# A change to a kernel

A Trainium2 kernel in raw Bass. Each change is traced through the code before it is run; then its result is given, and at the end why.

## The inputs

The reference program's inputs, by name, type and shape:

~~~text
x: float32 [128, 32, 512]
cond_512: float32 [128, 64]
L0_cond_weights: float32 [4, 32, 32, 3]
L0_cond_biases: float32 [4, 32]
L0_cond_mod_w: float32 [4, 32, 64]
L0_cond_mod_b: float32 [4, 32]
L0_ffn_w_gate_up: float32 [2752, 512]
L0_ffn_w_down: float32 [512, 1376]
L1_cond_weights: float32 [4, 32, 32, 3]
L1_cond_biases: float32 [4, 32]
L1_cond_mod_w: float32 [4, 32, 64]
L1_cond_mod_b: float32 [4, 32]
L1_ffn_up: float32 [16, 32, 128]
L1_ffn_down: float32 [16, 128, 32]
L1_ffn_perm: int32 [512]
~~~

## The kernel

This version passes the check below. Parts that the changes do not touch are left out, as marked.

~~~python
from contextlib import ExitStack
import numpy as np
import concourse.bass as bass
from concourse import mybir
F32 = mybir.dt.float32
F32R = mybir.dt.float32r
I32 = mybir.dt.int32
ALU = mybir.AluOpType
ACT = mybir.ActivationFunctionType
BATCH, CH, LEN = 128, 32, 512
P = 128
J = 4
NBLK = LEN // J
STYLE = 64
KT = 3
LAYERS = 4
SCALE = float(1.0 / np.sqrt(CH * KT ** 2))
EPS = 1e-8
BLUR = [0.125, 0.375, 0.375, 0.125]
TB = 16
TOK = TB * CH
TURNS = BATCH // TB
GB = 4
GROUPS = BATCH // GB
SUBS = TB // GB
HB = TB // 2
HN = HB * CH
INNER = NBLK - 2
TQ, TL, TU = 5, 7, 9
WINDOWS = 3 * J
FF = 1376
FCH = [(c, min(P, FF - c)) for c in range(0, FF, P)]
NF = len(FCH)
HEADS, HM = 16, 128
HPQ = P // CH
SEG = 3
NX, N1, NY, NZ, NV, NVB = 12, 10, 17, 14, 12, 9
A0, A1, A2, A3, D3, D1, S2, S3 = range(8)
NTAB = 8
def compose_coefficients():
    kb = np.convolve(np.array(BLUR), np.array(BLUR)) * 2.0
    c = np.zeros((TQ, KT, TL), np.float32)
    for q in range(TQ):
        for k in range(KT):
            for la in range(TL):
                at = 2 * (la - 3) + 4 + k - q
                if 0 <= at < len(kb):
                    c[q, k, la] = kb[at]
    return c
class Sems:
    def __init__(self, ctx, nc, L):
        def sem(name):
            return ctx.enter_context(nc.semaphore(f"{name}_{L}"))
# ... lines 54 to 71 left out
        self.conv_ready = sem("conv_ready")
# ... lines 73 to 80 left out
        self.out_ready = sem("out_ready")
# ... lines 82 to 98 left out
            self.y_ready = sem("y_ready")
OUT0 = 1
E_DMAS = J * J
STEPS = 6
STEP_SQ, STEP_SUMS, STEP_TAB, STEP_A4 = 11, 12, 25, 26
STEP_LIFT = 36
STEP_STYLED = 47
# ... lines 106 to 111 left out
        self.before = vec_before
# ... lines 113 to 126 left out
def build(nc, d, out):
    x1_dram = nc.dram_tensor("x1_scratch", [BATCH, CH, J, NBLK], F32, kind="Internal").ap()
    x_of = [d["x0"], x1_dram]
    y_of = [x1_dram, out]
    a4_dram = [nc.dram_tensor(f"a4_rows_{L}", [BATCH, CH], F32, kind="Internal").ap() for L in range(2)]
    edge_dram = [nc.dram_tensor(f"edge_rows_{L}", [2 * SEG, J, GROUPS, GB, CH], F32, kind="Internal").ap()
                 for L in range(2)]
    MM = nc.tensor.matmul
    V = nc.vector
    with ExitStack() as top:
        def sb(name, shape, dt=F32, c=top):
            return c.enter_context(nc.sbuf_tensor(name, shape, dt))
        bank = [top.enter_context(nc.psum_tensor(f"bank{i}", [P, 512], F32)) for i in range(8)]
        sems = [Sems(top, nc, L) for L in range(2)]
        zeroed = top.enter_context(nc.semaphore("zeroed"))
        pick_in = top.enter_context(nc.semaphore("pick_in"))
        zeros_ready = top.enter_context(nc.semaphore("zeros_ready"))
        pick_ready = top.enter_context(nc.semaphore("pick_ready"))
# ... lines 145 to 163 left out
        rows = sb("rows", [2 * SEG, SUBS, 512], F32R)
        pick = sb("pick", [2 * SEG, P], F32R)
# ... lines 166 to 181 left out
        def by_layer(v):
            return v.rearrange("p (l n) -> p l n", l=LAYERS)
# ... lines 184 to 191 left out
            def __init__(self, eng, vec):
                self.eng, self.vec, self.done = eng, vec, 0
            def __call__(self, ins):
                self.done += 1
                ins.then_inc(self.vec, 1)
                self.eng.wait_ge(self.vec, self.done)
            def at(self, step):
                assert self.done == step, (self.done, step)
        def load_styles(sp, L):
            S = sems[L]
            for dst, src in ((cond, d["cond"]), (modw, d["modw"][L]), (wio, d["wio"][L]),
                             (modb[:], d["modb"][L])):
                sp.dma_start(dst, src).then_inc(S.style_in, 16)
        def load_lifts(sp, L):
            S = sems[L]
            for dst, src in ((w2r[:], d["w2r"][L]), (coef[:], d["coef"]), (w4[:], d["w4"][L]),
                             (bias[:], d["bias"][L]), (ident[:], d["ident"]), (lift1, d["lift1"][L]),
                             (lift3a[:], d["lift3a"][L]), (lift3b[:], d["lift3b"][L])):
                sp.dma_start(dst, src).then_inc(S.lift_in, 16)
        N_STYLE, N_LIFT = 4, 8
        def load_a4(q, L, t):
            q.dma_start(a4[:], a4_dram[L].rearrange("b o -> (b o)")[bass.ds(t * TOK, TOK)]
                        .partition_broadcast(KT * CH)).then_inc(sems[L].a4_in, 16)
        def spread(sp, L, hh):
            for g in range(J):
                tiles = 3 if g == 0 else 2
                for j in range(J):
                    sp.dma_start(taps_e[CH * j:CH * (j + 1), g + j:g + j + J * (tiles - 1) + 1:J,
                                        hh * HN:(hh + 1) * HN],
                                 h3[CH * g:CH * (g + 1), 0:tiles, :]).then_inc(sems[L].e_in[hh], 16)
        def style_products(pe, L, b):
            pe.wait_ge(sems[L].style_in, 16 * N_STYLE)
            for l in range(LAYERS):
                last = MM(b[:, l * BATCH:(l + 1) * BATCH], modw[:, l, :], cond, start=True, stop=True)
            last.then_inc(sems[L].prods, 1)
        def style_sums(pe, L, b):
            pe.wait_ge(sems[L].vec, STEP_SQ)
            for l in range(LAYERS):
                last = MM(b[:, l * BATCH:(l + 1) * BATCH], wsq[:, l, :, :].rearrange("p r o -> p (r o)"),
                          sq[:, l, :], start=True, stop=True)
            last.then_inc(sems[L].prods, 1)
        def style_flip(pe, L, b):
            pe.wait_ge(sems[L].vec, STEP_TAB)
            pe.wait_ge(sems[L].lift_in, 16 * N_LIFT)
            nc.tensor.transpose(b[:, 0:CH], tab2[0:CH, 0, :], ident[0:CH, 0:CH]).then_inc(sems[L].prods, 1)
        def style_root(act, L):
            act.wait_ge(sems[L].vec, STEP_SUMS)
            nc.scalar.activation(dj, va, ACT.Sqrt).then_inc(sems[L].roots, 1)
        def style_factors_1(dve, L, link, b):
            S = sems[L]
# ... lines 242 to 254 left out
        def style_factors_2(dve, L, link, b):
            S = sems[L]
# ... lines 257 to 270 left out
        def style_factors_3(dve, L, link, b):
            S = sems[L]
# ... lines 273 to 287 left out
        def style_factors_4(dve, L, link):
            for r in range(GB):
                q = slice(CH * r, CH * (r + 1))
                link(V.tensor_copy(tg[q, 0:D3, :], tab[q, :, r::GB]))
                link(V.tensor_copy(tg[q, D3:NTAB, :], tab2[q, :, r::GB]))
            for n, f in enumerate((D1, S2, S3)):
                link(V.tensor_scalar(bt[:, n, :], tg[:, f, :], bias[:, n:n + 1], None, ALU.mult))
        def step(pe, L, t, n, banks):
            S = sems[L]
            a, b = banks
            hh, st = divmod(n, 3)
            if n > 0:
                pe.wait_ge(S.kept, STEPS * t + n)
            if st == 0:
                pe.wait_ge(S.seed, 4 * t + 2 * (hh + 1))
                MM(a[:, 0:HN], lift1[:, 0:P], r0, start=True, stop=True)
                last = MM(a[0:CH, HN:2 * HN], lift1[:, P:P + CH], r0, start=True, stop=True)
            if st == 1:
                la, lb = (x.rearrange("p a b -> p (a b)") for x in (lift2a[:], lift2b))
                for c0, at in ((0, 0), (3 * CH, HN)):
                    MM(a[:, at:at + HN], la[:, c0:c0 + P], h1a[:], start=True, stop=False)
                    last = MM(a[:, at:at + HN], lb[:, c0:c0 + P], h1b, start=False, stop=True)
            if st == 2:
                MM(a[:, 0:HN], lift3b[:, 0:P], h2b[:], start=True, stop=True)
                MM(a[:, HN:2 * HN], lift3a[:, 0:P], h2a[:], start=True, stop=False)
                MM(a[:, HN:2 * HN], lift3b[:, P:2 * P], h2b[:], start=False, stop=True)
                last = MM(b[0:CH, 0:HN], lift3a[:, P:P + CH], h2a[:], start=True, stop=True)
            last.then_inc(S.lifted, 1)
        def first_matrix(dve, L, t, hh):
            S = sems[L]
            f = tab[0:KT * CH, A3, bass.ds(t * TB + hh * HB, HB)].unsqueeze(2).to_broadcast([KT * CH, HB, CH])
            w = w4[:].unsqueeze(1).to_broadcast([KT * CH, HB, CH])
            V.tensor_tensor(r0.rearrange("p (b o) -> p b o", b=HB), w, f, ALU.mult).then_inc(S.seed, 1)
            dve.wait_ge(S.a4_in, 16 * t + 16)
            dve.wait_ge(S.seed, 4 * t + 2 * hh + 1)
            V.tensor_tensor(r0, r0, a4[:, hh * HN:(hh + 1) * HN], ALU.mult).then_inc(S.seed, 1)
        def keep(dve, L, t, n, banks):
            S = sems[L]
# ... lines 326 to 340 left out
        def net_tiles(steps, one, two, ta, bd, e, banks, net_in):
            G = steps.groups
            wide = G * SEG
            def view(t, n):
                return t[:, 0:wide * n].rearrange("p (g s n) -> p g s n", g=G, s=SEG)
            return {"nx": view(one, NX), "n1": view(two, N1), "ny": view(one, NY), "nz": view(two, NZ),
                    "nv": view(one, NV), "nvb": view(two, NVB), "ta": ta, "view": view,
                    "no": ta[:, 0:SEG * G * J].rearrange("p (s j g) -> p s g j", s=SEG, j=J),
                    "bd": bd.rearrange("p (l n) -> p l n", n=P),
                    "e": e.rearrange("p (r s n) -> p r s n", r=2, s=SEG),
                    "steps": steps, "banks": banks, "net_in": net_in}
        def net_products(pe, L, T, stage):
            S = sems[L]
            bd, at = T["bd"], T["steps"]
            G = at.groups
            banks = T["banks"][stage]
            def taps(dst, l, ks, moving):
                for n, (k, src) in enumerate(zip(ks, moving)):
                    last = MM(dst, bd[:, l * KT + k, :], src, start=(n == 0), stop=(n == len(ks) - 1))
                last.then_inc(S.net, 1)
            def win(t, g0, gn, a, n):
                return T[t][:, g0:g0 + gn, :, a:a + n].rearrange("p g s n -> p (g s) n")
            def cols(b, gn, n):
                return b[:, 0:gn * SEG * n].rearrange("p (g n) -> p g n", n=n)
            if stage == 1:
                pe.wait_ge(S.net_in, T["net_in"])
                pe.wait_ge(S.vec, at.x)
                for c, (g0, gn) in enumerate(at.one_chunks):
                    taps(cols(banks[c], gn, N1), 0, range(KT), [win("nx", g0, gn, k, N1) for k in range(KT)])
            if stage == 2:
                pe.wait_ge(S.vec, at.one)
                for c, (g0, gn) in enumerate(at.one_chunks):
                    taps(cols(banks[2 * c], gn, 9), 1, (0, 2), [win("n1", g0, gn, 1, 9), win("n1", g0, gn, 0, 9)])
                    taps(cols(banks[2 * c + 1], gn, 8), 1, (1,), [win("n1", g0, gn, 1, 8)])
            if stage == 3:
                pe.wait_ge(S.vec, at.z)
                for c, (g0, gn) in enumerate(at.v_chunks):
                    taps(cols(banks[c], gn, NV), 2, range(KT), [win("nz", g0, gn, k, NV) for k in range(KT)])
            if stage == 4:
                pe.wait_ge(S.vec, at.vb)
                dst = banks[0][:, 0:SEG * G * J].rearrange("p (s g j) -> p g s j", s=SEG, j=J)
                taps(dst, 3, range(KT), [T["nvb"][:, :, :, k:k + 7:2] for k in range(KT)])
            if stage == 5:
                pe.wait_ge(S.vec, at.o)
                for s in range(SEG):
                    last = nc.tensor.transpose(banks[0][0:G * J, s * P:(s + 1) * P],
                                               T["ta"][:, s * G * J:(s + 1) * G * J], ident[:])
                last.then_inc(S.net, 1)
        def net_values(dve, L, T, link, stage):
            S = sems[L]
            at = T["steps"]
            G = at.groups
            own = slice(at.g0, at.g0 + G)
            banks = T["banks"].get(stage)
            def evacuate(b, dst, g0, gn, n, fa_, fb_):
                src = b[:, 0:gn * SEG * n].rearrange("p (g s n) -> p g s n", g=gn, s=SEG)
                g = slice(at.g0 + g0, at.g0 + g0 + gn)
                x = tg[:, fa_, g].unsqueeze(2).unsqueeze(3).to_broadcast([P, gn, SEG, n])
                y = bt[:, fb_, g].unsqueeze(2).unsqueeze(3).to_broadcast([P, gn, SEG, n])
                link(V.tensor_tensor(dst, src, x, ALU.mult))
                link(V.tensor_tensor(dst, dst, y, ALU.add))
            def blur(dst, src, n, gain):
                w = [src[:, :, :, t:t + n].rearrange("p g s n -> p (g s) n") for t in range(4)]
                o = dst[:, :, :, 0:n].rearrange("p g s n -> p (g s) n")
                u = T["view"](T["ta"], n).rearrange("p g s n -> p (g s) n")
                link(V.tensor_tensor(u, w[1], w[2], ALU.add))
                link(V.tensor_scalar(u, u, gain * BLUR[1], None, ALU.mult))
                link(V.tensor_tensor(o, w[0], w[3], ALU.add))
                link(V.scalar_tensor_tensor(o, o, gain * BLUR[0], u, ALU.mult, ALU.add))
# ... lines 410 to 463 left out
        def net_left(pe, L, T, stage):
            at = T["steps"]
            pe.wait_ge(sems[L].vec, (at.x, at.one, at.y, at.v, at.o, at.edge)[stage])
        def store_edges(sp, L, T, stored):
            at = T["steps"]
            sp.wait_ge(sems[L].vec, at.edge)
            G = at.groups
            for j in range(J):
                sp.dma_start(edge_dram[L][:, j, at.g0:at.g0 + G, :, :].rearrange("r g b o -> g r (b o)"),
                             T["e"][j * G:(j + 1) * G].rearrange("p r s n -> p (r s) n").bitcast(F32)
                             ).then_inc(sems[L].edge_out, 16)
            sp.wait_ge(sems[L].edge_out, 16 * J * stored)
        def load_x(sp, L, t):
            for j in range(J):
                sp.dma_start(xin[CH * j:CH * (j + 1), :, :],
                             x_of[L][bass.ds(t * TB, TB), :, j, :].rearrange("b c n -> c b n")
                             ).then_inc(sems[L].x_in, 16)
        def load_rows(sp, L, t):
            for j in range(J):
                sp.dma_start(rows[:].bitcast(F32).rearrange("r g (b j o) -> r (g b) j o", b=GB, j=J)[:, :, j, :],
                             edge_dram[L][:, j, bass.ds(t * SUBS, SUBS), :, :].rearrange("r g b o -> r (g b) o")
                             ).then_inc(sems[L].rows_in, 16)
        def load_res(sp, L, t, s, res):
            NR = res.shape[1]
            x_rows = x_of[L].rearrange("b c j n -> (b c) (j n)")
            sp.dma_start(res[:, s % NR, :], x_rows[bass.ds(t * TOK + s * P, P), :]).then_inc(sems[L].res_in[s % NR], 16)
        def store_out(sp, L, t, s, res):
            NR = res.shape[1]
            y_rows = y_of[L].rearrange("b c j n -> (b c) (j n)")
            sp.wait_ge(sems[L].out_ready, SUBS * t + s + 1 + OUT0)
            sp.dma_start(y_rows[bass.ds(t * TOK + s * P, P), :], res[:, s % NR, :]).then_inc(sems[L].out_done[s % NR], 16)
        def reload_res(sp, L, t, s, res):
            NR = res.shape[1]
            if L == 0:
                sp.wait_ge(sems[L].ends_kept, SUBS * t + s + 1)
            sp.wait_ge(sems[L].out_done[s % NR], 16 * (SUBS // NR * t + s // NR + 1))
            load_res(sp, L, *((t, s + NR) if s + NR < SUBS else (t + 1, s + NR - SUBS)), res)
        def sync_turn(sp, L, t, res, edges=None):
            S = sems[L]
            NR = res.shape[1]
            sp.wait_ge(S.conv_ready, SUBS * t + SUBS)
            load_x(sp, L, t + 1)
            load_rows(sp, L, t + 1)
            for hh in range(2):
                sp.wait_ge(S.kept, STEPS * t + STEPS + 3 * (hh + 1))
                spread(sp, L, hh)
            if edges is not None:
                store_edges(sp, L, edges, 2)
            for s in range(SUBS):
                store_out(sp, L, t, s, res)
                reload_res(sp, L, t, s, res)
        def convolve(pe, L, t, zero_rows=None):
            S = sems[L]
            pe.wait_ge(S.x_in, 16 * J * t + 16 * J)
            if zero_rows is None:
                pe.wait_ge(S.rows_in, 16 * J * t + 16 * J)
            for g in range(SUBS):
                if g % 2 == 0:
                    pe.wait_ge(S.e_in[g // 2], 16 * E_DMAS * t + 16 * E_DMAS)
                MM(bank[g][:, :], pick[:], rows[:, g, :] if zero_rows is None else zero_rows,
                   start=True, stop=False)
                for bb in range(GB):
                    b = GB * g + bb
                    dst = bank[g][0:INNER, P * bb:P * (bb + 1)].rearrange("p (j o) -> p j o", j=J)
                    for s in (-1, 0, 1):
                        last = MM(dst, xin[:, b, 1 + s:1 + s + INNER],
                                  taps_e[:, J * (1 - s):J * (2 - s), CH * b:CH * (b + 1)],
                                  start=False, stop=(bb == GB - 1 and s == 1 and zero_rows is None))
                if zero_rows is None:
                    last.then_inc(S.conv_ready, 1)
            if zero_rows is not None:
                pe.wait_ge(S.rows_in, 16 * J * t + 16 * J)
                for g in range(SUBS):
                    MM(bank[g][:, :], pick[:], rows[:, g, :], start=False, stop=True).then_inc(S.conv_ready, 1)
        def three(dst, w_hi, w_lo, m_hi, m_lo, first, final):
            MM(dst, w_hi, m_hi, start=first, stop=False)
            MM(dst, w_hi, m_lo, start=False, stop=False)
            return MM(dst, w_lo, m_hi, start=False, stop=final)
        def z_view(z, g):
            return z[:, :, P * g:P * (g + 1)].rearrange("p j (b o) -> p b j o", b=GB)
        def z_bank(g):
            return bank[g][:, :].rearrange("p (b j o) -> p b j o", b=GB, j=J)
        def z_high_parts(act, L, t, z_hi):
            for g in range(SUBS):
                act.wait_ge(sems[L].conv_ready, SUBS * t + g + 1)
                nc.scalar.activation(z_view(z_hi, g), z_bank(g), ACT.Copy).then_inc(sems[L].z_high, 1)
        def z_low_parts(dve, L, t, z_hi, z_lo):
            for g in range(SUBS):
                dve.wait_ge(sems[L].z_high, SUBS * t + g + 1)
                V.tensor_tensor(z_view(z_lo, g), z_bank(g), z_view(z_hi, g).bitcast(F32),
                                ALU.subtract).then_inc(sems[L].z_ready, 1)
        def add_residual(dve, L, t, res, banks, end=None):
            S = sems[L]
            NR = res.shape[1]
            for s in range(SUBS):
                dve.wait_ge(S.acc_ready, SUBS * t + s + 1)
                if end is not None and s >= 2:
                    dve.wait_ge(S.res_end_in, 16)
                    V.tensor_tensor(end[:, s % 2, :], banks[s][:, :], end[:, s % 2, :], ALU.add).then_inc(S.out_ready, 1)
                    continue
                dve.wait_ge(S.res_in[s % NR], 16 * (SUBS // NR * t + s // NR + 1))
                V.tensor_tensor(res[:, s % NR, :], banks[s][:, :], res[:, s % NR, :], ALU.add).then_inc(S.out_ready, 1)
        with ExitStack() as ctx:
            S, N = sems
            with ExitStack() as second:
                up = sb("up", [3 * CH, HEADS, HM], F32R, second)
                up_part = sb("up_part", [3 * CH, HEADS, HM], F32R, second)
                stage = sb("stage", [3 * CH, HEADS, HM], F32, second)
# ... lines 572 to 588 left out
            with ExitStack() as pre:
# ... lines 590 to 593 left out
                T = net_tiles(NetSteps(0, GROUPS, STEP_STYLED, 0), before_rows[:], two, ta, bd, e,
# ... lines 595 to 606 left out
            N_GU = len(pieces)
            pieces += [(d["dn"][i0:i0 + m, :], dn_hi[0:m, i, :], dn_lo[0:m, i, :])
                       for i, (i0, m) in enumerate(FCH)]
            def pair(c):
                return bank[2 * (c % 2)], bank[2 * (c % 2) + 1]
            BRIDGE = {1: {1: ("style", 0)}, 2: {1: ("style", 1)}, 3: {1: ("style", 2)}, 4: {1: ("net", 1)},
# ... lines 613 to 615 left out
            NT = (GROUPS // 2) * SEG
# ... lines 617 to 621 left out
            def bridge_banks(c, n):
                a, b = pair(c + 1)
                return (a, b) if n != 1 else (b, a)
            with nc.Block() as block:
                @block.sync
                def _(sp):
                    load_styles(sp, 0)
                    sp.dma_start(pick_raw, d["pick"]).then_inc(pick_in, 16)
                    load_lifts(sp, 0)
                    sp.dma_start(xe1[:], d["xe0"]).then_inc(S.net_in, 16)
# ... lines 632 to 650 left out
                    t = TURNS - 1
                    sp.wait_ge(S.conv_ready, SUBS * TURNS)
                    load_styles(sp, 1)
                    load_lifts(sp, 1)
# ... lines 655 to 663 left out
                    spread(sp, 1, 0)
                    sp.wait_ge(S.second_ready, NF * TURNS)
                    x_rows = x_of[0].rearrange("b c j n -> (b c) (j n)")
                    sp.dma_start(res_end[:], x_rows[t * TOK + 2 * P:(t + 1) * TOK, :]
# ... lines 668 to 673 left out
                def _(pool):
# ... lines 675 to 681 left out
                    def keep_ends(t, s, tile):
                        pool.wait_ge(S.out_ready, SUBS * t + s + 1 + OUT0)
                        tile = tile[:, s % 2, :].rearrange("p (j n) -> p n j", j=J)
                        ends = xe1[:, bass.ds(t * SUBS + s, 1), :, :]
                        for e, n0 in ((0, 0), (1, NBLK - 2)):
                            last = nc.gpsimd.tensor_copy(ends[:, 0, e, :].rearrange("p (n j) -> p n j", j=J),
                                                         tile[:, n0:n0 + 2, :])
                        last.then_inc(S.ends_kept, 1)
# ... lines 690 to 695 left out
                def _(pe):
                    def gate_up(t, c, between=None):
                        i0, m = FCH[c]
                        if c >= 2:
                            pe.wait_ge(S.mul_done, NF * t + c - 1)
                        for which, ready in ((0, S.first_ready), (1, S.second_ready)):
                            if which == 1 and between is not None:
# ... lines 703 to 709 left out
                    def down(t, c):
                        i0, m = FCH[c]
                        pe.wait_ge(S.hid_ready, NF * t + c + 1)
                        for s in range(SUBS):
                            hi = hid_hi[0:m, c % 2, P * s:P * (s + 1)]
                            lo = hid_lo[0:m, c % 2, P * s:P * (s + 1)]
                            last = three(bank[4 + s][:, :], hi, lo, dn_hi[0:m, c, :], dn_lo[0:m, c, :],
                                         c == 0, c == NF - 1)
                            if c == NF - 1:
                                last.then_inc(S.acc_ready, 1)
                        if c < NF - 1:
                            last.then_inc(S.down_done, 1)
                    def bridge(t, c, place):
                        kind, n = BRIDGE.get(c, {}).get(place, (None, 0))
                        if kind is not None:
                            pe.wait_ge(S.mul_done, NF * t + c)
                        if kind == "style":
                            (style_products, style_sums, style_flip)[n](pe, 1, pair(c + 1)[0])
                        if kind == "net":
                            net_products(pe, 1, T1, n)
                        if kind == "step":
                            step(pe, 1, 0, n, bridge_banks(c, n))
                    def bridge_left(c):
                        for kind, n in BRIDGE.get(c, {}).values():
                            if kind == "style":
                                pe.wait_ge(N.vec, (STEP_SQ, STEP_SUMS, STEP_A4)[n])
                            if kind == "net":
                                net_left(pe, 1, T1, n)
                            if kind == "step":
                                pe.wait_ge(N.kept, n + 1)
                    def turn(t, more):
                        pe.wait_ge(S.out_ready, SUBS * t + OUT0)
                        if more:
                            step(pe, 0, t + 1, 0, (bank[4], bank[5]))
                        pe.wait_ge(S.z_ready, SUBS * t + SUBS)
                        for c in range(NF):
                            if more and 2 <= c <= STEPS:
                                pe.wait_ge(S.kept, STEPS * t + STEPS + c)
                            if not more:
                                bridge_left(c - 1)
                                gate_up(t, c, lambda: bridge(t, c, 0))
                            else:
                                gate_up(t, c)
                            other = pair(c + 1)
                            if c >= 1:
                                pe.wait_ge(S.mul_done, NF * t + c)
                            if more and 1 <= c < STEPS:
                                step(pe, 0, t + 1, c, other)
                            if not more:
                                bridge(t, c, 1)
                            if c == 1 and more:
                                pe.wait_ge(S.kept, STEPS * t + STEPS + 1)
                            if c >= 1:
                                down(t, c - 1)
                        down(t, NF - 1)
                        pe.wait_ge(S.mul_done, NF * t + NF)
                        if more:
                            convolve(pe, 0, t + 1)
                        else:
                            convolve(pe, 1, 0)
                    style_products(pe, 0, bank[0])
                    style_sums(pe, 0, bank[1])
                    style_flip(pe, 0, bank[2])
                    first = (bank[4], bank[5])
                    step(pe, 0, 0, 0, first)
                    step(pe, 0, 0, 1, first)
                    net_products(pe, 0, T, 1)
                    step(pe, 0, 0, 2, first)
                    step(pe, 0, 0, 3, first)
                    net_products(pe, 0, T, 2)
                    step(pe, 0, 0, 4, first)
                    step(pe, 0, 0, 5, first)
                    net_products(pe, 0, T, 3)
                    net_products(pe, 0, T, 4)
                    net_products(pe, 0, T, 5)
                    net_left(pe, 0, T, 3)
                    pe.wait_ge(pick_ready, 1)
                    pe.wait_ge(zeros_ready, 1)
                    convolve(pe, 0, 0, zero_rows)
                    net_left(pe, 0, T, 5)
                    pe.wait_ge(S.piece_lo, len(pieces))
                    with pe.Fori(0, TURNS - 1) as t:
                        turn(t, True)
                    turn(TURNS - 1, False)
                @block.scalar
                def _(act):
                    def load_piece(i):
                        src, hi, lo = pieces[i]
                        act.dma_start(places[i % 4][0:hi.shape[0], 0:hi.shape[1]], src).then_inc(S.piece_in[i % 4], 16)
                    for i in range(4):
                        load_piece(i)
                    act.wait_ge(pick_in, 16)
                    nc.scalar.activation(pick[:], pick_raw, ACT.Copy).then_inc(pick_ready, 1)
                    style_root(act, 0)
                    for i, (src, hi, lo) in enumerate(pieces):
# ... lines 805 to 810 left out
                    act.wait_ge(zeroed, 1)
                    nc.scalar.activation(zero_rows, taps_e[CH:CH + 2 * SEG, 0, :], ACT.Copy).then_inc(zeros_ready, 1)
                    def turn(t, more):
                        if more:
                            act.wait_ge(S.seed, 4 * t + 4)
                            load_a4(act, 0, t + 1)
                        z_high_parts(act, 0, t, z_hi)
                        for c in range(NF):
                            m = FCH[c][1]
                            act.wait_ge(S.first_ready, NF * t + c + 1)
                            if c >= 2:
                                act.wait_ge(S.hid_ready, NF * t + c - 1)
                            nc.scalar.activation(hid[0:m, c % 2, :], pair(c)[0][0:m, :], ACT.Silu).then_inc(S.act_done, 1)
                            if not more and c == 2:
                                style_root(act, 1)
                    with act.Fori(0, TURNS - 1) as t:
                        turn(t, True)
                    turn(TURNS - 1, False)
                    act.wait_ge(S.second_ready, NF * TURNS)
                    for dst, src in ((prow_i[:], d["perm_row"].partition_broadcast(P)), (pcol_i[:], d["perm_col"]),
                                     (posrow[:], d["pos_row"].partition_broadcast(P)), (poscol[:], d["pos_col"])):
                        act.dma_start(dst, src).then_inc(N.piece_in[1], 16)
                    act.dma_start(stage[:], d["up"]).then_inc(N.piece_in[0], 16)
                    act.dma_start(bd_1[:], d["bd"][1]).then_inc(N.net_in, 16)
                    act.dma_start(hd[:], d["hd"]).then_inc(N.piece_in[2], 16)
                @block.vector
                def _(dve):
# ... lines 838 to 841 left out
                    first = (bank[4], bank[5])
                    dve.engine_nop().then_inc(S.out_ready, OUT0)
                    first_matrix(dve, 0, 0, 0)
                    style_factors_4(dve, 0, link)
# ... lines 846 to 871 left out
                    def hidden(t, c, m):
                        k = c % 2
                        if c >= 2:
                            dve.wait_ge(S.down_done, (NF - 1) * t + c - 1)
                        V.tensor_copy(hid_hi[0:m, k, :], hid[0:m, k, :]).then_inc(S.high_done, 1)
                        dve.wait_ge(S.high_done, NF * t + c + 1)
                        V.tensor_tensor(hid_lo[0:m, k, :], hid[0:m, k, :], hid_hi[0:m, k, :].bitcast(F32),
                                        ALU.subtract).then_inc(S.hid_ready, 1)
                    def turn(t, more):
                        if more:
                            first_matrix(dve, 0, t + 1, 0)
                        z_low_parts(dve, 0, t, z_hi, z_lo)
                        if more:
                            keep(dve, 0, t + 1, 0, (bank[4], bank[5]))
                        for c in range(NF):
                            m = FCH[c][1]
                            if not more:
                                bridge(c, 0)
                            dve.wait_ge(S.act_done, NF * t + c + 1)
                            dve.wait_ge(S.second_ready, NF * t + c + 1)
                            V.tensor_tensor(hid[0:m, c % 2, :], hid[0:m, c % 2, :], pair(c)[1][0:m, :],
                                            ALU.mult).then_inc(S.mul_done, 1)
                            dve.wait_ge(S.mul_done, NF * t + c + 1)
                            hidden(t, c, m)
                            other = pair(c + 1)
                            if more and 1 <= c < STEPS:
                                keep(dve, 0, t + 1, c, other)
                            if not more:
                                bridge(c, 1)
                        add_residual(dve, 0, t, res, bank[4:8], None if more else res_end)
# ... lines 902 to 904 left out
        with ExitStack() as ctx:
            B, S = sems
# ... lines 907 to 914 left out
            NH = 2 * HPQ
            STEP_AT = {0: 1, 2: 2, 6: 3, 9: 4, 13: 5}
# ... lines 917 to 925 left out
            NET_AT = {1: 1, 5: 2, 9: 3, 13: 4, 15: 5}
            STEP_AT_FIRST = {2: 1, 3: 2, 7: 3, 11: 4, 14: 5}
            obanks = (bank[0], bank[1], bank[6], bank[7])
            with nc.Block() as block:
                @block.sync
                def _(sp):
                    for s in range(2):
                        sp.wait_ge(B.out_done[s], 16 * (2 * TURNS))
                    for s in range(SUBS):
                        load_res(sp, 1, 0, s, res)
                    sync_turn(sp, 1, 0, res, T2)
                    with sp.Fori(1, TURNS - 1) as t:
                        sync_turn(sp, 1, t, res)
                    for s in range(SUBS):
                        store_out(sp, 1, TURNS - 1, s, res)
                    for s in range(SUBS):
                        sp.wait_ge(S.out_done[s], 16 * TURNS)
                @block.gpsimd
                def _(pool):
                    G = nc.gpsimd
# ... lines 946 to 955 left out
                    for j in range(J):
                        G.tensor_scalar(scatter[:, j, :], posrow[:], pcol[:, j:j + 1], None, ALU.is_equal).then_inc(S.onehot, 1)
                @block.tensor
                def _(pe):
                    def permute(t, q):
                        if q >= 2:
                            pe.wait_ge(S.t_ready, HEADS * t + HPQ * (q - 1))
                        dst = bank[q % 2][:, :]
                        for j in range(J):
                            w = gather[:, j, P * q:P * (q + 1)]
                            MM(dst, w, z_hi[:, j, :], start=(j == 0), stop=False)
                            last = MM(dst, w, z_lo[:, j, :], start=False, stop=(j == J - 1))
                        last.then_inc(S.perm_ready, 1)
                    def head_up(t, h):
                        pe.wait_ge(S.t_ready, HEADS * t + h + 1)
                        if h >= 2:
                            pe.wait_ge(S.act_done, HEADS * t + h - 1)
                        MM(bank[2 + h % 2][:, :], up[:, h, :], tp[:, h % NH, :],
                           start=True, stop=True).then_inc(S.first_ready, 1)
                    def heads_down(t, q):
                        pe.wait_ge(S.act_done, HEADS * t + HPQ * (q + 1))
                        if q >= 2:
                            pe.wait_ge(S.y_ready, J * t + q - 1)
                        for r in range(HPQ):
                            h = HPQ * q + r
                            last = MM(bank[4 + q % 2][CH * r:CH * (r + 1), :], hd[:, h, :], hid[:, h % NH, :],
                                      start=True, stop=True)
                        last.then_inc(S.sum_ready, 1)
                    def turn(t, more, first=False):
                        pe.wait_ge(S.out_ready, SUBS * t + OUT0)
                        if more and not first:
                            step(pe, 1, t + 1, 0, cbanks)
                        pe.wait_ge(S.z_ready, SUBS * t + SUBS)
                        if first:
                            pe.wait_ge(S.gathers, 1 + J)
                        permute(t, 0)
                        permute(t, 1)
                        if first:
                            step(pe, 1, t + 1, 0, cbanks)
                        if first:
                            pe.wait_ge(S.up_high, 4)
                            pe.wait_ge(S.piece_lo, 4)
                            pe.wait_ge(S.piece_in[2], 16)
                        for h in range(HEADS + 2):
                            if h < HEADS:
                                head_up(t, h)
                            if h in (3, 7):
                                permute(t, 2 + h // 4)
                            steps = STEP_AT_FIRST if first else STEP_AT
                            if first and (h in NET_AT or h in steps):
                                pe.wait_ge(S.kept, STEPS + 1 + sum(a < h for a in steps))
                                net_left(pe, 1, T2, sum(a < h for a in NET_AT))
                            if more and h in steps:
                                step(pe, 1, t + 1, steps[h], cbanks)
                            if first and h in NET_AT:
                                net_products(pe, 1, T2, NET_AT[h])
                            if h >= 5 and h % 4 == 1:
                                heads_down(t, (h - 5) // 4)
                        if more:
                            pe.wait_ge(S.kept, STEPS * t + 2 * STEPS)
                        if first:
                            net_left(pe, 1, T2, 5)
                            pe.wait_ge(S.onehot, 1 + J)
                        for qs in (range(J - 1), range(J - 1, J)):
                            for s in range(SUBS):
                                for q in qs:
                                    if s == 0:
                                        pe.wait_ge(S.y_ready, J * t + q + 1)
                                    MM(obanks[s][:, :], y_hi[:, q, P * s:P * (s + 1)], scatter[:, q, :],
                                       start=(q == 0), stop=False)
                                    last = MM(obanks[s][:, :], y_lo[:, q, P * s:P * (s + 1)], scatter[:, q, :],
                                              start=False, stop=(q == J - 1))
                                if q == J - 1:
                                    last.then_inc(S.acc_ready, 1)
                        if more:
                            pe.wait_ge(S.out_ready, SUBS * t + 2 + OUT0)
                            convolve(pe, 1, t + 1)
                    turn(0, True, True)
                    with pe.Fori(1, TURNS - 1) as t:
                        turn(t, True)
                    turn(TURNS - 1, False)
                def split_high(act, t, h):
                    src = bank[h // HPQ % 2][CH * (h % HPQ):CH * (h % HPQ + 1), :]
                    if h % HPQ == 0:
                        act.wait_ge(S.perm_ready, J * t + h // HPQ + 1)
                    if h >= NH:
                        act.wait_ge(S.first_ready, HEADS * t + h - NH + 1)
                    if h % 2 == 0:
                        nc.scalar.activation(tp[2 * CH:3 * CH, h % NH, :], src, ACT.Copy)
                    nc.scalar.activation(tp[0:CH, h % NH, :], src, ACT.Copy).then_inc(S.t_high, 1)
                def split_low(dve, t, h):
                    src = bank[h // HPQ % 2][CH * (h % HPQ):CH * (h % HPQ + 1), :]
                    high = tp[0:CH, h % NH, :].bitcast(F32)
                    dve.wait_ge(S.t_high, HEADS * t + h + 1)
                    last = V.tensor_tensor(tp[CH:2 * CH, h % NH, :], src, high, ALU.subtract)
                    if h % 2 == 1:
                        last = V.tensor_copy(tp[2 * CH:3 * CH, h % NH, :], high)
                    last.then_inc(S.t_ready, 1)
                @block.scalar
                def _(act):
                    for s in range(2):
                        act.wait_ge(B.out_done[s], 16 * (2 * TURNS))
                    def split_up():
                        act.wait_ge(S.piece_in[0], 16)
                        for i in range(4):
                            h = slice(4 * i, 4 * i + 4)
                            nc.scalar.activation(up_part[2 * CH:3 * CH, h, :], stage[2 * CH:3 * CH, h, :],
                                                 ACT.Copy).then_inc(S.piece_hi, 1)
                            nc.scalar.activation(up[0:2 * CH, h, :], stage[0:2 * CH, h, :], ACT.Copy).then_inc(S.up_high, 1)
                    def turn(t, more, first=False):
                        if more:
                            act.wait_ge(S.seed, 4 * t + 4)
                            load_a4(act, 1, t + 1)
                        nc.scalar.activation(warm[:], bias[:, 0:1], ACT.Gelu)
                        z_high_parts(act, 1, t, z_hi)
                        if first:
                            split_up()
                        for h in range(HPQ):
                            split_high(act, t, h)
                        for h in range(HEADS + 2):
                            if h < HEADS:
                                act.wait_ge(S.first_ready, HEADS * t + h + 1)
                                if h >= NH:
                                    act.wait_ge(S.sum_ready, J * t + h // HPQ - 1)
                                nc.scalar.activation(hid[:, h % NH, :], bank[2 + h % 2][:, :], ACT.Gelu).then_inc(S.act_done, 1)
                            if h + HPQ < HEADS:
                                split_high(act, t, h + HPQ)
                            if h >= 5 and h % 4 == 1:
                                q = (h - 5) // 4
                                act.wait_ge(S.sum_ready, J * t + q + 1)
                                nc.scalar.activation(y_hi[:, q, :], bank[4 + q % 2][:, :], ACT.Copy).then_inc(S.y_high, 1)
                    turn(0, True, True)
                    with act.Fori(1, TURNS - 1) as t:
# ... lines 1089 to 1091 left out
                def _(dve):
# ... lines 1093 to 1095 left out
                    link.done = T1["steps"].edge
                    dve.engine_nop().then_inc(S.out_ready, OUT0)
                    dve.wait_ge(S.piece_in[1], 16 * 4)
                    V.tensor_copy(prow[:], prow_i[:]).then_inc(S.gathers, 1)
                    dve.wait_ge(S.gathers, 1)
                    for j in range(J):
                        V.tensor_scalar(gather[:, j, :], prow[:], poscol[:, j:j + 1], None, ALU.is_equal).then_inc(S.gathers, 1)
                    def turn(t, more, first=False):
                        if more and not first:
                            first_matrix(dve, 1, t + 1, 0)
                        z_low_parts(dve, 1, t, z_hi, z_lo)
                        if first:
                            first_matrix(dve, 1, t + 1, 0)
                            net_values(dve, 1, T2, link, 0)
                        if more and not first:
                            keep(dve, 1, t + 1, 0, cbanks)
                        for h in range(HPQ):
                            split_low(dve, t, h)
                        if first:
                            keep(dve, 1, t + 1, 0, cbanks)
                        for h in range(HEADS + 2):
                            steps = STEP_AT_FIRST if first else STEP_AT
                            if more and h in steps:
                                keep(dve, 1, t + 1, steps[h], cbanks)
                            if first and h in NET_AT:
                                net_values(dve, 1, T2, link, NET_AT[h])
                            if h + HPQ < HEADS:
                                split_low(dve, t, h + HPQ)
                            if h >= 5 and h % 4 == 1:
                                q = (h - 5) // 4
                                dve.wait_ge(S.y_high, J * t + q + 1)
                                V.tensor_tensor(y_lo[:, q, :], bank[4 + q % 2][:, :], y_hi[:, q, :].bitcast(F32),
                                                ALU.subtract).then_inc(S.y_ready, 1)
                        add_residual(dve, 1, t, res, obanks)
                    turn(0, True, True)
# ... lines 1131 to 1133 left out
def layouts(x, cond_512, w, perm, L1_ffn_up, L1_ffn_down, L0_ffn_w_gate_up, L0_ffn_w_down):
# ... lines 1135 to 1141 left out
    for weights, biases, mod_w, mod_b in w:
        per["modw"].append(np.tile(mod_w.transpose(2, 0, 1), (1, 1, J)))
        per["modb"].append(np.tile(mod_b.T, (J, 1)))
        per["bias"].append(np.tile(biases.T, (GB, 1)))
# ... lines 1146 to 1158 left out
        per["w2r"].append(np.tile(weights[1].transpose(1, 2, 0), (J, 1, 1)))
# ... lines 1160 to 1177 left out
    pick = np.zeros((2, SEG, P), f)
# ... lines 1179 to 1188 left out
    a["up"] = np.tile(L1_ffn_up.transpose(1, 0, 2), (3, 1, 1))
# ... lines 1190 to 1195 left out
def kernel(x, cond_512, L0_cond_weights, L0_cond_biases, L0_cond_mod_w, L0_cond_mod_b, L0_ffn_w_gate_up,
# ... lines 1197 to 1208 left out
    for name, v in arrays.items():
        v = np.ascontiguousarray(v)
        ins[f"in_{name}"] = v
        d[name] = nc.dram_tensor(f"in_{name}", v.shape, mybir.dt.from_np(v.dtype), kind="ExternalInput").ap()
    out = nc.dram_tensor("out_y", [BATCH, CH, J, NBLK], F32, kind="ExternalOutput").ap()
# ... lines 1214 to 1218 left out
~~~

## The check

Each version is built for the chip and then run in the instruction-level simulator with its race detector on. The run must end, and the outputs must be finite and agree with the reference within bounds. A version can fail by a data race, a semaphore race, a deadlock, NaN or inf, wrong values, a read of memory that it has not written, or a refusal by the build. The simulator fills memory that was never written with NaN and refuses most reads of bytes that still belong to an earlier tile. The race detector takes semaphore waits and drains, with what follows from them, as order. Queue order serves between TensorE's matmuls and transposes, except in the row-tile case below; on another engine it does not order a compute instruction's write after an earlier compute instruction's read, whatever the distance. It also counts as data races, when nothing orders them, two engines on one PSUM bank and 32-partition quadrant, reads included; two matmuls from different row tiles of one tiling mode into one bank and quadrant; and two Pool instructions in which different Q7 cores both read or both write the same 16 partitions, the cores being counted from each operand's start partition. A wait on an engine's compute instruction covers its earlier compute instructions. Most reads of SBUF or PSUM bytes last written under another tensor's name are refused, padding included.

## Change 1, to the kernel above

~~~diff
--- before.py
+++ after.py
@@ -512,6 +512,8 @@
             for s in range(SUBS):
                 store_out(sp, L, t, s, res)
                 reload_res(sp, L, t, s, res)
+        def conv_bank(g):
+            return bank[(g + 2) % SUBS]
         def convolve(pe, L, t, zero_rows=None):
             S = sems[L]
             pe.wait_ge(S.x_in, 16 * J * t + 16 * J)
@@ -520,11 +522,13 @@
             for g in range(SUBS):
                 if g % 2 == 0:
                     pe.wait_ge(S.e_in[g // 2], 16 * E_DMAS * t + 16 * E_DMAS)
-                MM(bank[g][:, :], pick[:], rows[:, g, :] if zero_rows is None else zero_rows,
+                if g == 2 and L == 1 and not (isinstance(t, int) and t == 0):
+                    pe.wait_ge(S.out_ready, SUBS * t - SUBS + 2 + OUT0)
+                MM(conv_bank(g)[:, :], pick[:], rows[:, g, :] if zero_rows is None else zero_rows,
                    start=True, stop=False)
                 for bb in range(GB):
                     b = GB * g + bb
-                    dst = bank[g][0:INNER, P * bb:P * (bb + 1)].rearrange("p (j o) -> p j o", j=J)
+                    dst = conv_bank(g)[0:INNER, P * bb:P * (bb + 1)].rearrange("p (j o) -> p j o", j=J)
                     for s in (-1, 0, 1):
                         last = MM(dst, xin[:, b, 1 + s:1 + s + INNER],
                                   taps_e[:, J * (1 - s):J * (2 - s), CH * b:CH * (b + 1)],
@@ -534,7 +538,7 @@
             if zero_rows is not None:
                 pe.wait_ge(S.rows_in, 16 * J * t + 16 * J)
                 for g in range(SUBS):
-                    MM(bank[g][:, :], pick[:], rows[:, g, :], start=False, stop=True).then_inc(S.conv_ready, 1)
+                    MM(conv_bank(g)[:, :], pick[:], rows[:, g, :], start=False, stop=True).then_inc(S.conv_ready, 1)
         def three(dst, w_hi, w_lo, m_hi, m_lo, first, final):
             MM(dst, w_hi, m_hi, start=first, stop=False)
             MM(dst, w_hi, m_lo, start=False, stop=False)
@@ -542,7 +546,7 @@
         def z_view(z, g):
             return z[:, :, P * g:P * (g + 1)].rearrange("p j (b o) -> p b j o", b=GB)
         def z_bank(g):
-            return bank[g][:, :].rearrange("p (b j o) -> p b j o", b=GB, j=J)
+            return conv_bank(g)[:, :].rearrange("p (b j o) -> p b j o", b=GB, j=J)
         def z_high_parts(act, L, t, z_hi):
             for g in range(SUBS):
                 act.wait_ge(sems[L].conv_ready, SUBS * t + g + 1)
@@ -766,6 +770,7 @@
                         if more:
                             convolve(pe, 0, t + 1)
                         else:
+                            bridge_left(NF - 1)
                             convolve(pe, 1, 0)
                     style_products(pe, 0, bank[0])
                     style_sums(pe, 0, bank[1])
@@ -996,9 +1001,8 @@
                             pe.wait_ge(S.up_high, 4)
                             pe.wait_ge(S.piece_lo, 4)
                             pe.wait_ge(S.piece_in[2], 16)
-                        for h in range(HEADS + 2):
-                            if h < HEADS:
-                                head_up(t, h)
+                        for h in range(HEADS):
+                            head_up(t, h)
                             if h in (3, 7):
                                 permute(t, 2 + h // 4)
                             steps = STEP_AT_FIRST if first else STEP_AT
@@ -1009,26 +1013,27 @@
                                 step(pe, 1, t + 1, steps[h], cbanks)
                             if first and h in NET_AT:
                                 net_products(pe, 1, T2, NET_AT[h])
-                            if h >= 5 and h % 4 == 1:
+                            if h in (5, 9, 13):
                                 heads_down(t, (h - 5) // 4)
                         if more:
                             pe.wait_ge(S.kept, STEPS * t + 2 * STEPS)
                         if first:
                             net_left(pe, 1, T2, 5)
                             pe.wait_ge(S.onehot, 1 + J)
-                        for qs in (range(J - 1), range(J - 1, J)):
+                        for qs in ((0, 1), (2,), (3,)):
+                            for q in qs:
+                                pe.wait_ge(S.y_ready, J * t + q + 1)
                             for s in range(SUBS):
                                 for q in qs:
-                                    if s == 0:
-                                        pe.wait_ge(S.y_ready, J * t + q + 1)
                                     MM(obanks[s][:, :], y_hi[:, q, P * s:P * (s + 1)], scatter[:, q, :],
                                        start=(q == 0), stop=False)
                                     last = MM(obanks[s][:, :], y_lo[:, q, P * s:P * (s + 1)], scatter[:, q, :],
                                               start=False, stop=(q == J - 1))
                                 if q == J - 1:
                                     last.then_inc(S.acc_ready, 1)
+                            if qs == (0, 1):
+                                heads_down(t, J - 1)
                         if more:
-                            pe.wait_ge(S.out_ready, SUBS * t + 2 + OUT0)
                             convolve(pe, 1, t + 1)
                     turn(0, True, True)
                     with pe.Fori(1, TURNS - 1) as t:
~~~

### Trace

1. The hunks, in order.
- New `conv_bank(g)` returns `bank[(g + 2) % SUBS]`, with SUBS = 16/4 = 4. So g = 0,1,2,3 map to banks 2,3,0,1.
- `convolve` writes through `conv_bank`, and for L = 1 with t other than the int 0 it waits at g = 2 on `out_ready`.
- The late `rows` matmuls of the zero_rows path use `conv_bank`.
- `z_bank` reads `conv_bank`.
- The last layer-0 turn gains `bridge_left(NF - 1)` before `convolve(pe, 1, 0)`.
- The layer-1 head loop runs 16 trips, not 18, and `heads_down` runs there at h = 5, 9, 13 only.
- The scatter is split into q passes (0,1), (2), (3) with hoisted `y_ready` waits. `heads_down(t, 3)` sits after the first pass, and the `out_ready` wait before `convolve` is gone.

2. Writers and readers of the convolution banks. The start matmul, the tap matmuls, the late `rows` matmul and `z_bank` (ScalarE high part, VectorE low part) all go through the same map. `conv_ready` is still raised in g order, and `z_high_parts` waits for SUBS*t+g+1. When ScalarE reads g = 0 (bank 2), TensorE may be in bank 3; VectorE follows `z_high`. No bank is shared.

3. First convolution, `convolve(pe, 0, 0, zero_rows)`. Bank 2 previously held `style_flip`, and `net_left(pe, 0, T, 3)` waits for vec `at.v`, beyond STEP_STYLED. Stage 4 is closed by stage 5's wait on `at.o`. Could stage 5's bank collide, since `net_left(pe, 0, T, 5)` comes after? The bank dictionary is left out. The old code wrote all four banks 0..3 before that wait as well; only their order changes, with `e_in[1]` now ahead of banks 0 and 1 and `e_in[0]` ahead of 2 and 3. A stage-5 bank of 2 or 3 would have needed `e_in[1]` to cover it, but that follows `kept` = 6 (printed for later turns), not stage-5 evacuation. The printed lines show no conflict.

4. Layer-0 loop. With `more`, steps c = 1..5 use `pair(c + 1)`; at c = 6 the wait is `kept` STEPS*t+12, all six steps. Before `convolve`, `mul_done` NF*t+NF means every Silu and multiply has read banks 0..3. NF = 11: chunk 10 uses banks 0,1 and chunk 9 banks 2,3. Any bank order is free. The next turn's `gate_up` waits `z_ready` SUBS*t+SUBS before touching banks 0,1.

5. Last layer-0 turn. `bridge(t, 10, ·)` may use `pair(11)` = banks 2,3, and g = 0 now writes bank 2 at once. The loop covers `bridge_left` only up to c = 9; the added `bridge_left(10)` covers c = 10, by `N.kept` n+1 for a step or `net_left` for a net stage. The tail of BRIDGE is left out, but each kind has its wait. Could it hang? VectorE runs `bridge(c, 1)` for c = 10 before `add_residual`, and TensorE has issued that product already. The `spread(sp, 1, 0)` in the sync queue does not depend on this convolution. For L = 1, t = 0 the g = 2 wait is skipped; banks 0,1 are covered by `mul_done`. Closed.

6. Guard value. `convolve(pe, 1, t + 1)` waits SUBS*(t+1)-SUBS+2+OUT0 = 4t+2+1, equal to the removed wait. From turn 0 the argument is int 1, so it waits for 3. In the Fori it is an expression and not an int, so it waits. Expressions such as `HEADS * t + h - 1` already use the same arithmetic. `add_residual` s = 0,1 reads obanks 0,1; g = 2,3 write banks 0,1. Matches.

7. Banks 2,3 for g = 0,1 without `out_ready`. Their last writers are `head_up(14)` (bank 2) and `head_up(15)` (bank 3); ScalarE's Gelu reads them. `heads_down(t, 3)` waits `act_done` HEADS*t+16 before `convolve`. Net banks in the first turn are closed by `net_left(pe, 1, T2, 5)`. VectorE may still read banks 0,1,6,7 in `add_residual`, which are different banks.

8. Does early convolution break another buffer? `z_hi` of turn t+1 is written after `conv_ready`, which follows turn t's permutes on TensorE, and TensorE had waited `z_ready`. `xin`, `rows` and `taps_e` keep their `x_in`, `rows_in`, `e_in` waits, and sync reloads them only after all four `conv_ready`.

9. Scatter into banks 0,1 earlier. `permute` q = 2,3 put heads 8..15 there. `head_up(15)` waits `t_ready` HEADS*t+16; VectorE raises it after its subtract and copy, which follow `t_high`. So both engines have read banks 0,1. Banks 6,7 have the `kept` STEPS*t+2*STEPS wait where steps run; the cbanks line is left out. In the last turn no steps run.

10. Cycle check with `heads_down(3)` after the (0,1) pass. That pass needs `y_ready` 4t+2: ScalarE and VectorE make q = 1 at h = 9 from `heads_down(1)`, issued at TensorE h = 9. The `kept` wait needs VectorE's last keep, at h = 13 (14 when first), ahead of its h = 17 wait. In the first turn `net_values` 5 is at h = 15, also ahead. ScalarE's Gelu at h = 12 needs `sum_ready` 4t+2, supplied at h = 9; its h = 17 wait for 4t+4 comes from `heads_down(3)`, which needs `act_done` 16 and `y_ready` 4t+2. Pass (2) needs `y_ready` 4t+3 (h = 13), pass (3) 4t+4. No cycle.

11. Bank 5 in `heads_down(3)`: the earlier user q = 1 is released by `y_ready` J*t+2, already awaited. The open scatter groups lie in banks 0,1,6,7, so the start flags for bank 5 do not clear them; the Trainium skill's PSUM page limits a first-matmul clear to its own bank and quadrants. Each obank gets start only at q = 0 high and stop at q = 3 low, and `acc_ready` is raised only in the last pass, where q = 3.

12. Dropped trips h = 16,17 held no step, net or permute: the tables end at 14 and 15. Next-turn writes of `hid` slots 4..7 wait on `first_ready`, which follows `heads_down(3)` on TensorE. Writes of `y_hi` wait on a later `sum_ready`, after the scatter.

13. Forecast. No fault is found. The riskiest new access is layer 1's convolution writing banks 2,3 while residuals are still being added; `pe.wait_ge(S.act_done, HEADS * t + HPQ * (q + 1))` closes it, and the moved `out_ready` wait closes banks 0,1. The remaining doubt lies in the bank tables left out. The version is expected to pass.

Verdict before the run: it passes the check (chance of passing: 88 in 100).

### Result

The version passed the check.

## Why change 1 passed

A near version failed with a data race:

~~~text
PsumBankConflict: PSUM bank conflict (core 0): PE WRITE(bank0) and the earlier DVE READ(bank0) both use PSUM bank 0, partitions 0-31, and nothing orders them: the earlier instruction is DVE instruction #751 and engine PE is only synchronized with DVE instructions through #750.
Prior Instruction I-4500 : DVE TensorTensor wait:S[res_in0_1]>=16 out=[dt.float32@res1_set:[[2048, 128], [1, 512]]] in=[dt.float32@bank0_set:[[512, 128], [1, 512]], dt.float32@res1_set:[[2048, 128], [1, 512]]] op=AluOpType.add  update:S[out_ready_1]++1
[cut]
~~~

From that version to this one:

~~~diff
--- before.py
+++ after.py
@@ -523,5 +523,5 @@
                 if g % 2 == 0:
                     pe.wait_ge(S.e_in[g // 2], 16 * E_DMAS * t + 16 * E_DMAS)
-                if g == 2 and L == 1 and not isinstance(t, int):
+                if g == 2 and L == 1 and not (isinstance(t, int) and t == 0):
                     pe.wait_ge(S.out_ready, SUBS * t - SUBS + 2 + OUT0)
                 MM(conv_bank(g)[:, :], pick[:], rows[:, g, :] if zero_rows is None else zero_rows,
~~~

The weakest place is the layer-1 convolution of the next turn, which overwrites banks 0 and 1 while VectorE may still be adding residuals out of `obanks` 0 and 1. The change drops the `out_ready` wait in front of `convolve(pe, 1, t + 1)` and, since `conv_bank` maps g = 0,1,2,3 to banks 2,3,0,1, sets it again at g == 2.

The call from `turn(0, True, True)` passes the plain integer 1. Under `not isinstance(t, int)` that call skipped the wait. The near version's message fits: a VectorE add reads bank0 and `res1` after `S[res_in0_1]>=16`, then raises `out_ready_1`. That is `add_residual` s = 0 in turn 0, and the TensorE write is likely the g = 2 start matmul.

With `not (isinstance(t, int) and t == 0)` the wait runs at t = 1 for 4 - 4 + 2 + 1 = 3, the value after s = 0 and s = 1. Of the layer-1 calls, only `convolve(pe, 1, 0)` skips it; there `mul_done` covers banks 0 and 1.

Banks 2 and 3 are released by `heads_down(t, J - 1)`, which waits `act_done` HEADS*t+16. The rule comes from the check and the message, and the Trainium skill's PSUM page agrees: two engines on one bank and quadrant need an order.

The trace in hindsight. The forecast was right. Step 6 decided it: "From turn 0 the argument is int 1, so it waits for 3" is exactly the call that the near version left unguarded. Step 7 closed banks 2 and 3 with `act_done` HEADS*t+16. Steps 3, 5 and 9 rested partly on left-out lines: the stage-5 bank, the tail of BRIDGE and `cbanks`. The pass settles those doubts for the checker; a chip run is not run. Step 13 ranked banks 2 and 3 as riskiest, while the near version's message shows bank 0 failing once the wait for banks 0 and 1 is skipped.

To carry over. When a wait moves into a helper behind a test on the loop index, list every call with the value and type it passes, peeled first turns included, and check that only a call whose earlier readers another wait covers skips it.
